# A change to a kernel

A Trainium2 kernel in raw Bass. Each change is traced through the code before it is run; then its result is given, and at the end why.

## The inputs

From the reference program:

~~~python
kernel_name = 'mk_xattn_ffn_d2_seqx_r8_2553f0'
~~~

The reference program's inputs, by name, type and shape:

~~~text
x: float32 [16, 64, 256]
ctx_512: float32 [16, 64, 64]
L0_ffn_router_w: float32 [8, 256]
L0_ffn_gate_w: float32 [8, 512, 256]
L0_ffn_up_w: float32 [8, 512, 256]
L0_ffn_down_w: float32 [8, 256, 512]
L1_xattn_Wq: float32 [2048, 256]
L1_xattn_w_kc_q: float32 [16, 128, 192]
L1_xattn_w_kc_kv: float32 [16, 128, 64]
L1_xattn_W_qr: float32 [16, 192, 64]
L1_xattn_W_kr: float32 [16, 64, 64]
L1_xattn_Wo: float32 [256, 2048]
L1_ffn_weight: float32 [256, 256]
L1_ffn_scale: float32 [256]
L1_ffn_expert_masks: float32 [32, 256, 256]
L1_ffn_router_w: float32 [32, 256]
~~~

## The kernel

This version passes the check below. Parts that the changes do not touch are left out, as marked.

~~~python
from contextlib import ExitStack
import numpy as np
import concourse.bass as bass
from concourse import mybir
F32, F32R, BF16, I32, U32 = mybir.dt.float32, mybir.dt.float32r, mybir.dt.bfloat16, mybir.dt.int32, mybir.dt.uint32
ALU, ACT, AX = mybir.AluOpType, mybir.ActivationFunctionType, mybir.AxisListType
P = 128
NT = 8
H = 256
S = 64
NPAIR = 16
NKV = 8
HD = 8
KVW = 2 * 2 * 4 * S
KV_TILE = KVW + 2 * NKV * 2 * (HD + 1)
EPS = 1e-5
# ... lines 17 to 24 stand in the diff
PACK = 4
B_BITS = 3
NPAIR_D = NE_D + NT - 1
NGROUP = 5
PAY = 2 * H
FIRST_ROWS = 5
NH = 16
NU = NH // 2
KD = 128
QD = 192
NUNIT = 6
F_W = 4 * H + 2 * QD + 2 * S
R_W = 2 * QD + P
FOLD_BANKS = ((7, 0, 1, 3),) + 3 * ((4, 5, 6, 7), (0, 1, 2, 3)) + ((4, 5, 6, 7),)
FOLD_SLOT = (7, 6, 0, 1, 2, 3, 4, 5)
MASKS_EACH = 4
UNITS = [(0, 0), (0, 1), (2, 0), (2, 1), (1, 0), (1, 1)]
SBUF_BASE, SBUF_END = 16512, 229344
C_IOTA, C_ROW, C_TILE, C_KCOS, C_KSIN, C_QCOS = 0, 128, 129, 137, 201, 265
C_W = C_QCOS + 3 * 2 * S
Q_SCALE = float(np.float32(1.0) / np.sqrt(np.float32(HD)))
class Chain:
    def __init__(self, eng, sem):
        self.eng, self.sem, self.base, self.n = eng, sem, 0, 0
    def __call__(self, ins):
        self.n += 1
        ins.then_inc(self.sem, 1)
        self.eng.wait_ge(self.sem, self.base + self.n)
    def enter(self, i, per):
        self.start = self.base + self.n
        self.base, self.n = self.start + i * per, 0
    def leave(self, trips, per):
        assert self.n == per, (self.n, per)
        self.base, self.n = self.start + trips * per, 0
class Routing:
    def __init__(self, sb, s, n_e, n_blk, choices):
# ... lines 61 to 64 left out
        self.top_i = sb(f"top_i{s}", [P, NT, 8], U32)
# ... lines 66 to 76 left out
        self.owner = sb(f"owner{s}", [P, n_blk], U32)
def build(nc, x, ctx_in, cst_in, sel_in, kv_in, router_w, ffn_w, fold_in,
          weight_t, scale, masks_t, router_dt, out):
    with ExitStack() as ctx:
        places = {}
        place = [SBUF_BASE]
        def sb(name, shape, dt=F32):
            n = int(np.prod(shape[1:])) * (2 if dt == BF16 else 4)
            at = place[0]
            place[0] = (at + n + 31) // 32 * 32
            places[name] = at
            return nc.alloc_sbuf_tensor_at(name, shape, dt, offset=at)
# ... lines 89 to 92 left out
        bank = [ctx.enter_context(nc.psum_tensor(f"bank{i}", [P, 512], F32)) for i in range(8)]
# ... lines 94 to 100 left out
        var = sb("var", [P, NT])
        half_bits = sb("half_bits", [P, NT], I32)
        rstd = sb("rstd", [P, NT])
        root_tmp = sb("root_tmp", [P, 2, NT])
        identf = sb("identf", [P, P])
        ones = sb("ones", [P, P])
        ones_b = sb("ones_b", [P, P], BF16)
        before = sb("before", [P, P], BF16)
        row_max = sb("row_max", [P, 4, NT])
        gate = sb("gate", [P, 2, NT])
        slot = sb("slot", [P, NBLK], U32)
        less_mean_q = sb("less_mean_q", [P, NT])
        kvr_place = place[0]
        kvr = sb("kvr", [P, NT, 2, S])
        rot = sb("rot", [P, 2 * NT, S])
        kvr2 = sb("kvr2", [P, 2 * NT, S])
        kvrT = sb("kvrT", [P, NT * P])
        b_place = place[0]
        raw = [sb(f"raw{i}", [P, 3, 4 * H]) for i in range(2)]
        w_sum = [sb(f"w_sum{i}", [P, 3]) for i in range(2)]
        w_sum2 = sb("w_sum2", [P, 3])
        magic = sb("magic", [P, 1])
        less_magic = sb("less_magic", [P, 1])
        w_rec = [sb(f"w_rec{i}", [P, 3]) for i in range(2)]
        w_mean = sb("w_mean", [P, NE, 3])
        W = sb("W", [P, NE, 3, 4 * H], BF16)
        r_raw = sb("r_raw", [NE, H])
        rT = sb("rT", [P, 2, NE])
        RB = Routing(sb, "_b", NE, NBLK, 2)
# ... lines 130 to 137 stand in the diff
        hs = [sb(f"hs{i}", [P, 6]) for i in range(4)]
        slot_part = sb("slot_part", [P, 2, NT, NBLK], BF16)
        slot_of = sb("slot_of", [P, 2, NBLK])
        spare = sb("spare", [P, NBLK])
        slot_f = sb("slot_f", [P, 2, NBLK])
        a_place = place[0]
        qn = [sb(f"qn{i}", [P, H]) for i in range(2)]
        rstd_q = sb("rstd_q", [P, NT])
        kv = sb("kv", [P, NT, KV_TILE])
        negsel = sb("negsel", [96, 4, 512], BF16)
        qT = [sb(f"qT{i}", [P, 2, P]) for i in range(2)]
        mx = sb("mx", [P, 4, 8])
        mx_rest = sb("mx_rest", [P, 32])
        mx_parts = sb("mx_parts", [P, 3, 32], BF16)
        mxT = [sb(f"mxT{i}", [96, P], BF16) for i in range(2)]
        pnat = [sb(f"pnat{i}", [P, 512]) for i in range(4)]
        pT = [sb(f"pT{i}", [P, 512]) for i in range(4)]
        o_sb = sb("o_sb", [P, 512])
        den_rec = sb("den_rec", [P, NPAIR, 2])
        att = sb("att", [P, H])
        raw.append(sb("raw2", [P, 3, 4 * H]))
        assert place[0] <= SBUF_END
        place[0] = a_place
        place[0] = a_place
        xq32 = sb("xq32", [P, NT, H])
        xrow = sb("xrow", [P, NT, XROW], BF16)
        xg = [sb(f"xg{i}", [P, XROW], BF16) for i in range(4)]
        xgT = [sb(f"xgT{i}", [P, H], BF16) for i in range(2)]
        relu = [sb(f"relu{i}", [P, FF]) for i in range(2)]
        hid = [sb(f"hid{i}", [P, FF]) for i in range(4)]
# ... lines 168 to 237 left out
        top_i_d = sb("top_i_d", [P, NT, 8], U32)
# ... lines 239 to 243 left out
        slot_u = sb("slot_u", [P, NT], U32)
        slot_lo = sb("slot_lo", [P, NT], U32)
        slot_block = sb("slot_block", [P, NT], U32)
# ... lines 247 to 252 left out
        pair_bi = sb("pair_bi", [P, 8 * NGROUP // PACK], U32)
# ... lines 254 to 257 left out
        owner_d = sb("owner_d", [P, NT], U32)
        final_at = sb("final_at", [P, NT - 1], U32)
# ... lines 260 to 277 left out
        x_rows = nc.dram_tensor("x_rows", (NT * P, XROW // 2), U32).ap()
# ... lines 279 to 291 left out
        dve_chain, pool_chain = sem("dve_chain"), sem("pool_chain")
# ... lines 293 to 298 left out
        gap_ready, gate_exp, hot_ready, counted = sem("gap_ready"), sem("gate_exp"), sem("hot_ready"), sem("counted")
        spots_ready, owner_summed, owner_ready = sem("spots_ready"), sem("owner_summed"), sem("owner_ready")
        block_e_ready = sem("block_e_ready")
        gathered = [sem(f"gathered{i}") for i in range(4)]
        xg_turned, xgT_ready, block_w_ready, gu_ready, hid_scaled = (sem(n) for n in ("xg_turned", "xgT_ready", "block_w_ready", "gu_ready", "hid_scaled"))
        h_scale_ready, relu_ready = sem("h_scale_ready"), sem("relu_ready")
        hid_done, runs_ready, h_turned, hT_ready, y_ready, y_copied = (sem(n) for n in ("hid_done", "runs_ready", "h_turned", "hT_ready", "y_ready", "y_copied"))
        y_stored = [sem(f"y_stored{i}") for i in range(2)]
        slot_parts_ready, slot_summed, slot_ready = (sem(n) for n in ("slot_parts_ready", "slot_summed", "slot_ready"))
        x2_ready, XNT_split = sem("x2_ready"), sem("XNT_split")
        scales_q_ready, XN_acted = sem("scales_q_ready"), sem("XN_acted")
        kv_rotated, kv_turned, kvrT_ready = sem("kv_rotated"), sem("kv_turned"), sem("kvrT_ready")
        f_loaded = [sem(f"f_loaded{u}") for u in range(NU)]
        A_split, A_copied, A_less, M_copied = sem("A_split"), sem("A_copied"), sem("A_less"), sem("M_copied")
        A_ready, A_done = (sem(n) for n in ("A_ready", "A_done"))
        V_done, M_ready, M_done = (sem(n) for n in ("V_done", "M_ready", "M_done"))
        q_ready, roped_ready, keyed, qrT_ready = (sem(n) for n in ("q_ready", "roped_ready", "keyed", "qrT_ready"))
        s_ready, s_less, s_exp, prob_ready = (sem(n) for n in ("s_ready", "s_less", "s_exp", "prob_ready"))
        prob_turned, probT_ready, c_ready, ctxT_ready = (sem(n) for n in ("prob_turned", "probT_ready", "c_ready", "ctxT_ready"))
        o_ready, x3_ready, pe_waited, first_half = sem("o_ready"), sem("x3_ready"), sem("pe_waited"), sem("first_half")
        d_loaded, wT_ready, WE_ready = (sem(n) for n in ("d_loaded", "wT_ready", "WE_ready"))
        rd_summed, rd_ready, x3_turned, xT_ready = (sem(n) for n in ("rd_summed", "rd_ready", "x3_turned", "xT_ready"))
        l_ready, l_copied, hot_d_ready, counted_d = (sem(n) for n in ("l_ready", "l_copied", "hot_d_ready", "counted_d"))
        scales_ready, l_summed, centred, x_tok_stored = (sem(n) for n in ("scales_ready", "l_summed", "centred", "x_tok_stored"))
        pairs_ready, one_hots_ready, one_hots_summed, owner_d_ready = (
            sem(n) for n in ("pairs_ready", "one_hots_ready", "one_hots_summed", "owner_d_ready"))
        var_ready, root_ready = sem("var_ready"), sem("root_ready")
        sorted_back = [sem(f"sorted_back{b}") for b in range(4, NT)]
        acc_cleared = sem("acc_cleared")
# ... lines 328 to 334 stand in the diff
            y, v, (a, b) = rstd[:, lo:hi], var[:, lo:hi], (root_tmp[:, i, lo:hi] for i in range(2))
            link(dve.tensor_scalar(half_bits[:, lo:hi], v.bitcast(I32), 1, None, ALU.arith_shift_right))
            link(dve.tensor_scalar(y.bitcast(I32), half_bits[:, lo:hi], -1.0, float(0x5F3759DF), ALU.mult, ALU.add))
            for _ in range(3):
                link(dve.tensor_tensor(a, y, y, ALU.mult))
                link(dve.scalar_tensor_tensor(b, a, -0.5, v, ALU.mult, ALU.mult))
                link(dve.scalar_tensor_tensor(y, b, 1.5, y, ALU.add, ALU.mult))
        def positions(dve, link, R, start, nth, B):
            n = R.choices * NT
            link(dve.tensor_tensor(R.base[:], R.base[:], start[:, None, :].to_broadcast([P, NT, R.n_e]), ALU.add))
            for k in range(R.choices):
                link(dve.tensor_tensor(R.picked[:], R.hot[:, k], R.base[:], ALU.mult))
                link(dve.tensor_reduce(R.pos[:, 0, k * NT:(k + 1) * NT], R.picked[:], AX.X, ALU.add))
            pos, lo, blk = (R.pos[:, i, :] for i in range(3))
            link(dve.tensor_copy(R.pos_i[:], pos))
            link(dve.tensor_scalar(R.pos_i[:], R.pos_i[:], 7, None, ALU.arith_shift_right))
            link(dve.tensor_copy(blk, R.pos_i[:]))
            link(dve.scalar_tensor_tensor(lo, blk, -float(P), pos, ALU.mult, ALU.add))
            link(dve.tensor_tensor(R.of_block[:, 0], blk[:, :, None].to_broadcast([P, n, R.n_blk]),
                                   cst[:, None, C_IOTA:C_IOTA + R.n_blk].to_broadcast([P, n, R.n_blk]), ALU.is_equal))
            for k in range(R.choices):
                c = slice(k * NT, (k + 1) * NT)
                dve.tensor_tensor(R.of_block[:, 1, c], R.of_block[:, 0, c],
                                  cst[:, C_TILE:C_TILE + NT, None].to_broadcast([P, NT, R.n_blk]), ALU.mult)
            dve.tensor_scalar(R.of_block[:, 2], R.of_block[:, 0], cst[:, C_ROW:C_ROW + 1], None, ALU.mult)
            dve.tensor_tensor(R.at_row[:], lo[:, :, None].to_broadcast([P, n, P]),
                              cst[:, None, C_IOTA:C_IOTA + P].to_broadcast([P, n, P]), ALU.is_equal).then_inc(spots_ready, 1)
            dve.wait_ge(owner_summed, nth)
            dve.tensor_copy(R.owner[:], B[:, 0:R.n_blk]).then_inc(owner_ready, 1)
# ... lines 364 to 403 left out
        def _(sp):
            def load_x(c):
                sp.dma_start(X[:, 2 * c:2 * c + 2, :], x.rearrange("(t p) d -> p t d", p=P)[:, 2 * c:2 * c + 2, :]).then_inc(rows_in[c], 16)
            def load_kv(t):
                sp.dma_start(kv[:, t, :], kv_in[t]).then_inc(kv_loaded[t % 4], 16)
            def load_expert(e):
                sp.dma_start(raw[e % 3][:].rearrange("p m n -> p (m n)"), ffn_w[e]).then_inc(raw_loaded[e % 3], 16)
            load_x(0)
            load_kv(0)
            sp.dma_start(negsel[:].bitcast(F32).rearrange("p a n -> p (a n)"), sel_in).then_inc(sel_loaded, 16)
            load_expert(0)
            for c in range(1, NT // 2):
                load_x(c)
            load_kv(1)
            load_expert(1)
            load_kv(2)
            load_expert(2)
            sp.dma_start(cst[:], cst_in).then_inc(cst_loaded, 16)
            sp.dma_start(ctx_sb[:].rearrange("p b d -> p (b d)"), ctx_in).then_inc(ctx_loaded, 16)
            sp.dma_start(r_raw[:], router_w).then_inc(r_loaded, 16)
            for e in range(3, NE):
                load_kv(e)
                sp.wait_ge(raw_used, e - 2)
                load_expert(e)
            def load_fold(u):
                sp.dma_start(folds[u][:], fold_in[u]).then_inc(f_loaded[u], 16)
            sp.wait_ge(raw_used, NE)
            load_fold(0)
            load_fold(5)
            sp.wait_ge(xrow_ready, 1)
            sp.dma_start(x_rows.rearrange("(t p) d -> p t d", p=P), xrow[:].bitcast(U32)).then_inc(xrow_stored, 16)
            sp.wait_ge(logits_ready, 1)
            sp.wait_ge(kvrT_ready, 2)
            sp.wait_ge(xrow_stored, 16)
            for n, u in enumerate((1, 2, 3, 4, 6)):
# ... lines 439 to 445 stand in the diff
                    sp.dma_start(yg[:, 2 * c:2 * c + 2, k, :], y_by_tile[:, k, 2 * c:2 * c + 2]).then_inc(rows_in[c], 16)
            sp.wait_ge(M_ready, 1)
            load_fold(NU - 1)
            sp.wait_ge(x2_ready, NT)
            sp.wait_ge(M_ready, 5)
            for dst, src in ((w_raw[:].rearrange("p k o -> p (k o)"), weight_t), (o_scale[:], scale), (rdT[:].rearrange("p k e -> p (k e)"), router_dt)):
                sp.dma_start(dst, src).then_inc(d_loaded, 16)
            for u in range(NU):
                sp.wait_ge(keyed, 2 * u + 4)
                lo = MASKS_EACH * FOLD_SLOT[u]
                hi = lo + MASKS_EACH
                sp.dma_start(WE[:, lo:hi], masks_t[lo:hi].rearrange("e p n -> p e n")).then_inc(f_loaded[u], 16)
            for t in range(NT):
                sp.wait_ge(centred, t + 1)
                sp.dma_start(x_tok[t * P:(t + 1) * P, :], pay[:, t, :]).then_inc(x_tok_stored, 16)
        @block.gpsimd
        def _(pool):
            link = Chain(pool, pool_chain)
            link(pool.memset(identf[:], 0.0))
            pool.affine_select(out=identf[:], in_=identf[:], compare_op=ALU.not_equal, fill=1.0, base=0,
                               pattern=[[-1, P]], channel_multiplier=1).then_inc(consts_built, 1)
            pool.memset(ones[:], 1.0).then_inc(consts_built, 1)
            link(pool.memset(ident[:], 0.0))
            pool.affine_select(out=ident[:], in_=ident[:], compare_op=ALU.not_equal, fill=1.0, base=0,
                               pattern=[[-1, P]], channel_multiplier=1).then_inc(consts_built, 1)
            pool.memset(ones_b[:], 1.0).then_inc(bconsts_built, 1)
            link(pool.memset(before[:], 0.0))
            pool.affine_select(out=before[:], in_=before[:], compare_op=ALU.is_ge, fill=1.0, base=0,
                               pattern=[[-1, P]], channel_multiplier=1).then_inc(bconsts_built, 1)
# ... lines 475 to 491 left out
            for j in range(NBLK + 8):
                if 7 <= j < NBLK + 7:
                    b = j - 7
                    pool.wait_ge(h_scale_ready, b + 1)
                    pool.tensor_scalar(hid[b % 4][:], hid[b % 4][:], hs[b % 4][:, 4:5], MAGIC, ALU.mult, ALU.add).then_inc(hid_scaled, 1)
                if 4 <= j < NBLK:
                    pool.wait_ge(xgT_ready, j - 2)
                    pool.wait_ge(gathered[j % 4], 16 * (j // 4))
                if j < NBLK:
                    pool.indirect_dma_start(out=xg[j % 4][:].bitcast(U32), out_offset=None, in_=x_rows,
                                            in_offset=bass.IndirectOffsetOnAxis(ap=RB.owner[:, j:j + 1], axis=0)).then_inc(gathered[j % 4], 16)
                if j == 8:
                    pool.wait_ge(slot_ready, 1)
                if j >= 8:
                    b = j - 8
                    pool.wait_ge(y_copied, b + 2)
                    pool.indirect_dma_start(out=y_rows, out_offset=bass.IndirectOffsetOnAxis(ap=slot[:, b:b + 1], axis=0),
                                            in_=y[b % 2][:], in_offset=None).then_inc(y_stored[b % 2], 16)
# ... lines 510 to 536 left out
        def _(pe):
# ... lines 538 to 645 left out
                                          XN[:, 2 * h + t, k * P:(k + 1) * P], identf[:])
                mm.then_inc(XN_turned, 1)
            pe.wait_ge(r_ready, 1)
            for t in range(NT):
                pe.wait_ge(XNT_ready, t // 2 + 1)
                for k in range(2):
                    mm = pe.matmul(bank[3][:, 64 + t * NE:64 + (t + 1) * NE], XNT[:, k, t * P:(t + 1) * P], rT[:, k, :],
                                   start=k == 0, stop=k == 1)
            mm.then_inc(logits_ready, 1)
            pe.wait_ge(hot_ready, 1)
            count(pe, RB.hot_b, NE, bank[4], counted)
            sort(pe, RB, bank[5], 1)
            pe.wait_ge(block_e_ready, 1)
            pe.wait_ge(owner_ready, 1)
            pe.sem_inc(h_turned, 2)
            def turn_rows(j, q, r):
                pe.wait_ge(gathered[r], 16 * q + 16)
                pe.wait_ge(xgT_ready, j + 1)
                for k in range(2):
                    mm = pe.transpose(bank[0].bitcast(BF16)[:, k * P:(k + 1) * P], xg[r][:, k * P:(k + 1) * P], ident[:])
                mm.then_inc(xg_turned, 1)
            def expert_of(j):
                return pe.value_load(block_ei[0:1, bass.ds(j, 1)], min_val=0, max_val=NE - 1)
            def run_of(i):
                return pe.value_load(run_e[0:1, bass.ds(i, 1)], min_val=0, max_val=(1 << 3 * RUN) - 1)
            def in_run(word, k):
                return (word >> (3 * k)) & (NE - 1)
            def gate_up(j, par, e):
                pe.wait_ge(xgT_ready, j + 2)
# ... lines 675 to 681 stand in the diff
                pe.wait_ge(hid_scaled, j + 1)
                for k in range(4):
                    mm = pe.transpose(bank[5][:, k * P:(k + 1) * P], hid[r][:, k * P:(k + 1) * P], identf[:])
                mm.then_inc(h_turned, 1)
            def down(j, par, e):
                pe.wait_ge(hT_ready, j + 2)
                pe.wait_ge(y_copied, j + 1)
                for k in range(4):
                    mm = pe.matmul(bank[6][:, 0:H], hidT[par][:, k * P:(k + 1) * P],
                                   W[:, bass.ds(e, 1), 2, k * H:(k + 1) * H].rearrange("p a o -> p (a o)"), start=k == 0, stop=k == 3)
                mm.then_inc(y_ready, 1)
            def fold_queries(u):
                pe.wait_ge(f_loaded[u], 16)
                for c in range(2):
                    at = bank[FOLD_BANKS[u][c]]
                    if u == 2:
                        pe.wait_ge(*((A_split, 2), (M_done, 1))[c])
                    elif u == 3:
                        pe.wait_ge(A_split, 3 + c)
                    elif u > 3:
                        pe.wait_ge(A_copied, 2 * (u - 4) + c + 1)
                    for h in range(2):
                        mm = pe.matmul(at[:, h * QD:(h + 1) * QD], f_wq[u][:, h, c * P:(c + 1) * P],
                                       f_kcq[u][:, h, :], start=True, stop=True)
                    mm.then_inc(A_ready, 1)
            def fold_values(u):
                at = bank[FOLD_BANKS[u][2]]
                if u >= 3:
                    pe.wait_ge(V_done, u - 1)
                if u == 3:
                    pe.wait_ge(M_done, 2)
                if u > 3:
                    pe.wait_ge(M_copied, 2 * (u - 3))
                for h in range(2):
                    pe.matmul(at[h * S:(h + 1) * S, 0:H], f_kv[u][:, h, :], f_wo[u][:, h, :], start=True, stop=True)
            def fold_keys(u):
                at = (bank[FOLD_BANKS[u][3]][:, 0:2 * P], bank[FOLD_BANKS[u][2]][:, 2 * P:4 * P])
                if u == 1:
                    pe.wait_ge(A_split, 1)
                elif u in (2, 3):
                    pe.wait_ge(M_done, u - 1)
                elif u > 3:
                    pe.wait_ge(M_copied, 2 * (u - 3) - 1)
                for c, (lo, n) in enumerate(((0, 64), (64, 128), (192, 64))):
                    k0 = 2 * QD + (64 if c == 2 else 0)
                    for r in range(2):
                        mm = pe.matmul(at[r][:, lo:lo + n], f_rot[u][r * S:(r + 1) * S, c * P:(c + 1) * P],
                                       f_rot[u][r * S:(r + 1) * S, k0:k0 + n], start=True, stop=True)
                mm.then_inc(M_ready, 1)
            for j in range(4):
                turn_rows(j, 0, j)
# ... lines 733 to 739 stand in the diff
                    e_up, e_down = in_run(word, r + 3), in_run(word, r)
                    turn_hidden(j, r)
# ... lines 742 to 754 stand in the diff
                    pe.wait_ge(hid_done, NBLK + 1)
                    fold_values(0)
            pe.sem_inc(keyed, 2)
            pe.sem_inc(s_ready, 1)
            pe.sem_inc(c_ready, 1)
            pe.wait_ge(y_copied, NBLK + 1)
            fold_keys(0)
            for u in range(1, NU):
                fold_queries(u)
                fold_values(u)
                fold_keys(u)
            def half(h, g):
                return h if g == 0 else 1 - h
            def place_of(h, b):
                return h if b % 2 == 0 else 1 - h
            def settle(mm, n):
                mm.then_inc(first_half, 1)
                pe.wait_ge(first_half, n)
                pe.sem_inc(pe_waited, 1)
            def split_ready(u):
                return (A_split, 2 * u + 2) if u < 2 else (A_less, u - 1)
            def keys_folded(u):
                return (M_done, u + 1) if u < 2 else (M_copied, 2 * (u - 1))
            def project(u, n):
                c, g = UNITS[n]
                if n == 0:
                    pe.wait_ge(*split_ready(u))
                pe.wait_ge(roped_ready, NUNIT * u + n + 1)
                if u == 0 and n == 1:
# ... lines 784 to 987 left out
        def _(act):
# ... lines 989 to 1013 left out
            def outputs(t):
                act.wait_ge(pv_ready, 2 * t + 2)
                if t:
                    act.wait_ge(o_turned, t)
                act.activation(o_sb[:], bank[6][:], ACT.Copy).then_inc(pv_read, 1)
# ... lines 1019 to 1025 left out
            for t in range(NT):
                for kvl in range(4):
                    exp(t, kvl)
                if t:
                    outputs(t - 1)
                over_mean(t)
                unturn_probs(t, 0)
                if t + 2 < NT:
                    queries(t + 2)
                for kvl in range(1, 4):
                    if t + 1 < NT:
                        magnitudes(t + 1, kvl - 1)
                    unturn_probs(t, kvl)
            outputs(NT - 1)
            act.wait_ge(kv_turned, 1)
            for h in range(2):
                act.activation(kvrT[:, h * 512:(h + 1) * 512], bank[h][:], ACT.Copy).then_inc(kvrT_ready, 1)
            act.wait_ge(r_turned, 1)
            act.activation(rT[:].rearrange("p k e -> p (k e)"), bank[3][:, 0:2 * NE], ACT.Copy).then_inc(r_ready, 1)
            for h in range(NT // 2):
                act.wait_ge(XN_turned, h + 1)
                act.activation(XNT[:, :, 2 * h * P:2 * (h + 1) * P], bank[4 + h % 4][:].rearrange("p (k n) -> p k n", k=2),
                               ACT.Copy).then_inc(XNT_ready, 1)
            act.wait_ge(xs_ready, 1)
            for t in range(NT):
                act.activation(xq32[:, t, :], XN[:, t, :], ACT.Identity, scale=row_max[:, 1, t:t + 1], bias=magic[:]).then_inc(xq_ready, 1)
            act.wait_ge(gap_ready, 1)
            act.activation(gate[:, 1, :], gate[:, 0, :], ACT.Exp).then_inc(gate_exp, 1)
            act.sem_inc(xgT_ready, 1)
            act.sem_inc(hT_ready, 1)
            act.sem_inc(y_copied, 1)
            def rows(j, par, r):
                act.wait_ge(xg_turned, j + 1)
                act.activation(hs[r][:, 0:1], xg[r][:, H:H + 2].bitcast(F32), ACT.Copy, scale=block_w[:, 0, bass.ds(j, 1)])
                act.activation(xgT[par][:], bank[0].bitcast(BF16)[:, 0:H], ACT.Copy).then_inc(xgT_ready, 1)
# ... lines 1061 to 1067 stand in the diff
            def outputs(j, h, par, r):
                act.wait_ge(y_ready, j + 1)
                if h:
                    act.wait_ge(y_stored[par], 16 * h)
                act.activation(y[par][:], bank[6][:, 0:H], ACT.Copy, scale=hs[r][:, 5:6]).then_inc(y_copied, 1)
            act.wait_ge(block_w_ready, 1)
            for j in range(4):
# ... lines 1075 to 1091 stand in the diff
            def fold(u):
                banks = [bank[i] for i in FOLD_BANKS[u]]
                for c in range(2):
                    act.wait_ge(A_ready, 2 * u + c + 1)
                    act.activation(AW_hi[u][:, c, :], banks[c][:, 0:2 * QD], ACT.Copy).then_inc(A_done, 1)
                if u >= 2:
                    for c in range(2):
                        act.activation(AW_full[u][:, c, :], banks[c][:, 0:2 * QD], ACT.Copy).then_inc(A_copied, 1)
                act.wait_ge(M_ready, u + 1)
                act.activation(VW[:, u, :], banks[2][:, 0:H], ACT.Copy).then_inc(V_done, 1)
                if u >= 2:
                    for r, keys in enumerate((banks[3][:, 0:2 * P], banks[2][:, 2 * P:4 * P])):
                        act.activation(MW[u][:, r, :], keys, ACT.Copy).then_inc(M_copied, 1)
            def exp(u, h):
                act.wait_ge(s_less, 2 * u + h + 5)
                act.activation(prob[:, :, h, :], prob[:, :, h, :], ACT.Exp).then_inc(s_exp, 1)
            def queries(u):
                for g in range(2):
                    act.wait_ge(keyed, 2 * u + g + 3)
                    act.wait_ge(s_ready, u + 1)
                    act.activation(qrT[:, g * 512:(g + 1) * 512], bank[2 + g][:], ACT.Copy).then_inc(qrT_ready, 1)
            def probs(u):
                for g in range(2):
                    act.wait_ge(prob_turned, 2 * u + g + 1)
                    act.wait_ge(c_ready, u + 1)
                    act.activation(probT[:, g * 512:(g + 1) * 512], bank[6 + g][:], ACT.Copy).then_inc(probT_ready, 1)
            def contexts(u):
                act.wait_ge(c_ready, u + 2)
                for g in range(2):
                    act.activation(ctxT[:, u, g * 512:(g + 1) * 512], bank[6 + g][:], ACT.Copy).then_inc(ctxT_ready, 1)
# ... lines 1122 to 1128 stand in the diff
                act.activation(XN[:, t, :], X[:, t, :], ACT.Identity, scale=rstd[:, t:t + 1], bias=less_mean_q[:, t:t + 1]).then_inc(XN_acted, 1)
            for h in range(NT // 2):
                act.wait_ge(XN_turned, NT // 2 + h + 1)
                act.activation(XNT_hi[:, :, 2 * h * P:2 * (h + 1) * P], bank[h][:].rearrange("p (k n) -> p k n", k=2),
                               ACT.Copy).then_inc(XNT_ready, 1)
            for u in range(NU):
                queries(u)
                if u:
                    probs(u - 1)
                exp(u, 0)
                if u:
                    contexts(u - 1)
                exp(u, 1)
            probs(NU - 1)
            contexts(NU - 1)
            def copy_x3(t):
                act.wait_ge(x3_turned, t + 1)
                if t >= 2:
                    act.wait_ge(l_ready, t - 1)
                act.activation(xT[t % 2][:], bank[4 + t % 2][:, 0:2 * P], ACT.Copy).then_inc(xT_ready, 1)
            def copy_logits(t):
                act.wait_ge(l_ready, t + 1)
                act.activation(l_d[:, t, :], bank[6][:, 0:NE_D], ACT.Copy).then_inc(l_copied, 1)
            for t in range(4):
                copy_x3(t)
                if t >= 1:
                    copy_logits(t - 1)
            copy_logits(3)
            for t in range(4, NT):
# ... lines 1158 to 1189 left out
        def _(dve):
# ... lines 1191 to 1320 left out
            link(dve.tensor_scalar(gate[:, 0, :], gate[:, 1, :], 1.0, None, ALU.add))
            link(dve.reciprocal(gate[:, 0, :], gate[:, 0, :]))
            link(dve.tensor_tensor(gate[:, 1, :], gate[:, 1, :], gate[:, 0, :], ALU.mult))
            dve.wait_ge(counted, 1)
            link(dve.tensor_copy(RB.base[:].rearrange("p t e -> p (t e)"), bank[4][:, 0:NT * NE]))
            link(dve.tensor_scalar(RB.counts_i[:, 0, :], bank[4][:, NT * NE:NT * NE + NE], float(P - 1), None, ALU.add))
            link(dve.tensor_scalar(RB.counts_i[:, 0, :], RB.counts_i[:, 0, :], 7, None, ALU.arith_shift_right))
            n_blocks, upto, start = (RB.counts[:, i, :] for i in range(3))
            link(dve.tensor_copy(n_blocks, RB.counts_i[:, 0, :]))
            link(dve.tensor_tensor_scan(upto, ones[:, 0:NE], n_blocks, 0.0, ALU.mult, ALU.add))
            link(dve.tensor_tensor(start, upto, n_blocks, ALU.subtract))
            link(dve.tensor_scalar(start, start, float(P), None, ALU.mult))
            positions(dve, link, RB, start, 1, bank[5])
            link(dve.tensor_tensor(below[:], upto[:, None, :].to_broadcast([P, NBLK, NE]),
                                   cst[:, C_IOTA:C_IOTA + NBLK, None].to_broadcast([P, NBLK, NE]), ALU.is_le))
            link(dve.tensor_reduce(block_e[:], below[:], AX.X, ALU.add))
            link(dve.tensor_scalar(block_e[:], block_e[:], float(NE - 1), None, ALU.min))
            dve.tensor_copy(block_ei[:], block_e[:]).then_inc(block_e_ready, 1)
            dve.wait_ge(slot_summed, 1)
            dve.tensor_scalar(slot_f[:, 0, :], bank[7][:, 0:NBLK], 0.0, cst[:, C_ROW:C_ROW + 1], ALU.is_ge, ALU.mult)
            link(dve.tensor_tensor(slot_f[:, 1, :], spare[:], bank[7][:, 0:NBLK], ALU.add))
            link(dve.tensor_tensor(slot_f[:, 1, :], slot_f[:, 1, :], slot_f[:, 0, :], ALU.add))
            dve.tensor_tensor(slot[:], slot_f[:, 1, :], bank[5][:, 0:NBLK], ALU.add).then_inc(slot_ready, 1)
            link(dve.tensor_tensor(w_prod[:, 0, :], w_mean[:, :, 0], w_mean[:, :, 0], ALU.mult))
            link(dve.tensor_tensor(w_prod[:, 0, :], w_prod[:, 0, :], w_mean[:, :, 1], ALU.mult))
            link(dve.tensor_scalar(w_prod[:, 1, :], w_mean[:, :, 2], 1.0 / QMAX, None, ALU.mult))
            link(dve.tensor_tensor(below[:], block_e[:, :, None].to_broadcast([P, NBLK, NE]),
                                   cst[:, None, C_IOTA:C_IOTA + NE].to_broadcast([P, NBLK, NE]), ALU.is_equal))
            for k in range(2):
# ... lines 1350 to 1356 stand in the diff
                so_far = run_part[:]
            dve.scalar_tensor_tensor(run_e[:], so_far, float(NE), block_e[:, 0:seventh:4], ALU.mult, ALU.add).then_inc(runs_ready, 1)
            dve.sem_inc(hid_done, 2)
            def hidden(j, r):
                par, h = r % 2, hs[r]
# ... lines 1362 to 1369 stand in the diff
                inverse = dve.reciprocal(h[:, 3:4], h[:, 2:3])
                dve.tensor_scalar(h[:, 5:6], h[:, 2:3], block_w[:, 1, bass.ds(j, 1)], None, ALU.mult)
                link(inverse)
# ... lines 1373 to 1383 stand in the diff
                banks = [bank[i] for i in FOLD_BANKS[u]]
                for c in range(2):
                    dve.wait_ge(A_done, 2 * u + c + 1)
                    dve.tensor_tensor(AW_lo[u][:, c, :], banks[c][:, 0:2 * QD], AW_hi[u][:, c, :].bitcast(F32),
                                      ALU.subtract).then_inc(A_split, 1)
                dve.wait_ge(M_ready, u + 1)
                dve.tensor_copy(MW[u][:, 0, :], banks[3][:, 0:2 * P])
                dve.wait_ge(V_done, u + 1)
                dve.tensor_copy(MW[u][:, 1, :], banks[2][:, 2 * P:4 * P]).then_inc(M_done, 1)
            def split_rest(u):
                dve.wait_ge(A_copied, 2 * (u - 2) + 2)
                dve.tensor_tensor(AW_lo[u][:], AW_full[u][:], AW_hi[u][:].bitcast(F32), ALU.subtract).then_inc(A_less, 1)
            def rope(u, n):
                c, g = UNITS[n]
                dve.wait_ge(q_ready, NUNIT * u + n + 1)
                dve.wait_ge(keyed, 2 * u + 2)
                src = bank[g][:].rearrange("p (b s) -> p b s", s=S)
                for r in range(2):
                    at = C_QCOS + (2 * c + r) * S
                    ins = dve.tensor_tensor(roped[n][:, r, :].rearrange("p (b s) -> p b s", s=S), src,
                                            cst[:, None, at:at + S].to_broadcast([P, 8, S]), ALU.mult)
                ins.then_inc(roped_ready, 1)
            def less_max(u, h):
                dve.wait_ge(s_ready, u + 2)
                if u:
                    dve.wait_ge(prob_turned, 2 * u)
                src = bank[4 + h][:].rearrange("p (t l) -> p t l", l=S)
                link(dve.tensor_reduce(s_stat[:, h, 0, :], src, AX.X, ALU.max))
                dve.tensor_tensor(prob[:, :, h, :], src, s_stat[:, h, 0, :, None].to_broadcast([P, NT, S]), ALU.subtract).then_inc(s_less, 1)
# ... lines 1413 to 1610 left out
    return np.repeat(one, S, axis=1).view(np.float32)
def context_rows(c):
    c = np.asarray(c)
    rows = c.reshape(NT, P, S).transpose(1, 0, 2)
    per_half = np.tile(c.transpose(1, 0, 2), (2, 1, 1))
    return np.concatenate([rows, per_half], axis=1).reshape(P, 3 * NT * S)
# ... lines 1617 to 1640 left out
    both = np.stack([qr, qr[:, :, :, ::-1]], axis=1).reshape(NU, P, 2 * QD)
# ... lines 1642 to 1649 left out
def kernel(**inputs):
# ... lines 1651 to 1654 left out
    inputs["L0_ffn_w"] = expert_weights(*(inputs[f"L0_ffn_{n}_w"] for n in ("gate", "up", "down")))
# ... lines 1656 to 1670 left out
~~~

## The check

Each version is built for the chip and then run in the instruction-level simulator with its race detector on. The run must end, and the outputs must be finite and agree with the reference within bounds. A version can fail by a data race, a semaphore race, a deadlock, NaN or inf, wrong values, a read of memory that it has not written, or a refusal by the build. The simulator fills memory that was never written with NaN and refuses most reads of bytes that still belong to an earlier tile. The race detector takes semaphore waits and drains, with what follows from them, as order. Queue order serves between TensorE's matmuls and transposes, except in the row-tile case below; on another engine it does not order a compute instruction's write after an earlier compute instruction's read, whatever the distance. It also counts as data races, when nothing orders them, two engines on one PSUM bank and 32-partition quadrant, reads included; two matmuls from different row tiles of one tiling mode into one bank and quadrant; and two Pool instructions in which different Q7 cores both read or both write the same 16 partitions, the cores being counted from each operand's start partition. A wait on an engine's compute instruction covers its earlier compute instructions. Most reads of SBUF or PSUM bytes last written under another tensor's name are refused, padding included.

## Change 1, to the kernel above

~~~diff
--- before.py
+++ after.py
@@ -17,8 +17,9 @@
 MAGIC = 1.5 * 2.0 ** 23
 NE = 8
 FF = 512
-NBLK = 24
+NBLK = 23
 RUN = 7
+ROUNDS = (NBLK - RUN) // 4
 XROW = 258
 QMAX = 127.0
 NE_D = 32
@@ -130,8 +131,8 @@
         below = sb("below", [P, NBLK, NE])
         block_e = sb("block_e", [P, NBLK])
         block_ei = sb("block_ei", [P, NBLK], U32)
-        run_part = sb("run_part", [P, NBLK // 4 - 1])
-        run_e = sb("run_e", [P, NBLK // 4 - 1], U32)
+        run_part = sb("run_part", [P, ROUNDS + 1])
+        run_e = sb("run_e", [P, ROUNDS + 1], U32)
         below2 = sb("below2", [P, NBLK, NE])
         block_w = sb("block_w", [P, 2, NBLK])
         w_prod = sb("w_prod", [P, 2, NE])
@@ -328,7 +329,7 @@
         dg_turned, dgT_ready, pT_ready, z_ready, z_added = (sem(n) for n in ("dg_turned", "dgT_ready", "pT_ready", "z_ready", "z_added"))
         block = ctx.enter_context(nc.Block())
         def rows_back(b):
-            return (gathered[b], 16 * (NBLK // 4) + 16) if b < 4 else (sorted_back[b - 4], 16)
+            return (gathered[b], 16 * len(range(b, NBLK, 4)) + 16) if b < 4 else (sorted_back[b - 4], 16)
         def row(a, t):
             return a[:, bass.ds(t, 1), :].rearrange("p a d -> p (a d)")
         def inverse_root(dve, link, lo=0, hi=NT):
@@ -439,7 +440,7 @@
                 sp.wait_ge(xgT_ready, 7 + 3 * n)
                 load_fold(u)
             for par in range(2):
-                sp.wait_ge(y_stored[par], 16 * (NBLK // 2))
+                sp.wait_ge(y_stored[par], 16 * len(range(par, NBLK, 2)))
             y_by_tile = y_rows[0:2 * NT * P].rearrange("(k t p) d -> p k t d", k=2, p=P)
             for c in range(NT // 2):
                 for k in range(2):
@@ -675,7 +676,7 @@
                 pe.wait_ge(hid_done, j + 1)
                 for k in range(2):
                     for m in range(2):
-                        mm = pe.matmul(bank[1 + 2 * m + par][:], xgT[par][:, k * P:(k + 1) * P],
+                        mm = pe.matmul(bank[2 + 2 * m - par][:], xgT[par][:, k * P:(k + 1) * P],
                                        W[:, bass.ds(e, 1), m, k * FF:(k + 1) * FF].rearrange("p a i -> p (a i)"), start=k == 0, stop=k == 1)
                 mm.then_inc(gu_ready, 1)
             def turn_hidden(j, r):
@@ -733,7 +734,7 @@
                 if j:
                     gate_up(j - 1, (j - 1) % 2, expert_of(j - 1))
             pe.wait_ge(runs_ready, 1)
-            with pe.Fori(0, NBLK // 4 - 1) as i:
+            with pe.Fori(0, ROUNDS) as i:
                 word = run_of(i)
                 for r in range(4):
                     j = 4 * i + r
@@ -742,13 +743,15 @@
                     turn_rows(j + 4, i + 1, r)
                     gate_up(j + 3, (r + 1) % 2, e_up)
                     down(j, r % 2, e_down)
-            word, last = run_of(NBLK // 4 - 2), expert_of(NBLK - 1)
-            for j in range(NBLK - 4, NBLK):
-                e_down = in_run(word, j - NBLK + 8) if j < NBLK - 1 else last
+            word = run_of(ROUNDS)
+            for k in range(RUN):
+                j = 4 * ROUNDS + k
                 turn_hidden(j, j % 4)
+                if j + 4 < NBLK:
+                    turn_rows(j + 4, ROUNDS + 1 + k // 4, j % 4)
                 if j + 3 < NBLK:
-                    gate_up(j + 3, (j + 1) % 2, last)
-                down(j, j % 2, e_down)
+                    gate_up(j + 3, (j + 3) % 2, in_run(word, k + 3))
+                down(j, j % 2, in_run(word, k))
                 if j == NBLK - 4:
                     fold_queries(0)
                 if j == NBLK - 3:
@@ -1061,7 +1064,7 @@
             def relus(j, par):
                 act.wait_ge(gu_ready, j + 1)
                 act.wait_ge(hid_done, j + 1)
-                act.activation(relu[par][:], bank[1 + par][:], ACT.Relu).then_inc(relu_ready, 1)
+                act.activation(relu[par][:], bank[2 - par][:], ACT.Relu).then_inc(relu_ready, 1)
             def hidden_rows(j, par):
                 act.wait_ge(h_turned, j + 3)
                 act.activation(hidT[par][:], bank[5][:], ACT.Identity, bias=less_magic[:]).then_inc(hT_ready, 1)
@@ -1075,17 +1078,12 @@
                 rows(j, j % 2, j)
                 if j:
                     relus(j - 1, (j - 1) % 2)
-            for i in range(NBLK // 4 - 1):
-                for r in range(4):
-                    j = 4 * i + r
-                    hidden_rows(j, r % 2)
-                    rows(j + 4, r % 2, r)
-                    relus(j + 3, (r + 1) % 2)
-                    outputs(j, 2 * i + r // 2, r % 2, r)
-            for j in range(NBLK - 4, NBLK):
+            for j in range(NBLK):
                 hidden_rows(j, j % 2)
+                if j + 4 < NBLK:
+                    rows(j + 4, j % 2, j % 4)
                 if j + 3 < NBLK:
-                    relus(j + 3, (j + 1) % 2)
+                    relus(j + 3, (j + 3) % 2)
                 outputs(j, j // 2, j % 2, j % 4)
             act.sem_inc(qrT_ready, 2)
             act.sem_inc(ctxT_ready, 2)
@@ -1122,7 +1120,7 @@
             for u in range(NU):
                 if u == NU - 2:
                     for par in range(2):
-                        act.wait_ge(y_stored[par], 16 * (NBLK // 2))
+                        act.wait_ge(y_stored[par], 16 * len(range(par, NBLK, 2)))
                 fold(u)
             act.wait_ge(scales_q_ready, 1)
             for t in range(NT // 2, NT):
@@ -1350,7 +1348,7 @@
                 link(dve.tensor_tensor(below2[:], below[:], w_prod[:, k:k + 1, :].to_broadcast([P, NBLK, NE]), ALU.mult))
                 link(dve.tensor_reduce(block_w[:, k, :], below2[:], AX.X, ALU.add))
             dve.sem_inc(block_w_ready, 1)
-            seventh = 4 * (NBLK // 4 - 2) + 1
+            seventh = 4 * ROUNDS + 1
             so_far = block_e[:, RUN - 1:RUN - 1 + seventh:4]
             for k in range(RUN - 2, 0, -1):
                 link(dve.scalar_tensor_tensor(run_part[:], so_far, float(NE), block_e[:, k:k + seventh:4], ALU.mult, ALU.add))
@@ -1362,8 +1360,8 @@
                 if not isinstance(j, int) or j >= 4:
                     dve.wait_ge(h_turned, j - 1)
                 dve.wait_ge(relu_ready, j + 1)
-                link(dve.scalar_tensor_tensor(hid[r][:], bank[1 + par][:], 0.0, relu[par][:], ALU.max, ALU.mult))
-                dve.tensor_tensor(hid[r][:], hid[r][:], bank[3 + par][:], ALU.mult).then_inc(hid_done, 1)
+                link(dve.scalar_tensor_tensor(hid[r][:], bank[2 - par][:], 0.0, relu[par][:], ALU.max, ALU.mult))
+                dve.tensor_tensor(hid[r][:], hid[r][:], bank[4 - par][:], ALU.mult).then_inc(hid_done, 1)
                 dve.wait_ge(hid_done, j + 3)
                 link(dve.tensor_reduce(h[:, 1:2], hid[r][:], AX.X, ALU.max, apply_absolute_value=True))
                 link(dve.tensor_scalar(h[:, 2:3], h[:, 1:2], h[:, 0:1], EPS, ALU.mult, ALU.max))
@@ -1373,11 +1371,13 @@
                 dve.tensor_scalar(h[:, 4:5], h[:, 3:4], h[:, 0:1], QMAX, ALU.mult, ALU.mult).then_inc(h_scale_ready, 1)
             for j in range(4):
                 hidden(j, j)
-            with dve.Fori(1, NBLK // 4) as i:
+            with dve.Fori(1, ROUNDS + 1) as i:
                 link.enter(i - 1, 16)
                 for r in range(4):
                     hidden(4 * i + r, r)
-                link.leave(NBLK // 4 - 1, 16)
+                link.leave(ROUNDS, 16)
+            for j in range(4 * ROUNDS + 4, NBLK):
+                hidden(j, j % 4)
             dve.sem_inc(roped_ready, 2)
             dve.sem_inc(s_less, 4)
             def fold(u):
~~~

### Trace

1. Hunks in order.
 - Constants: NBLK 24→23, new ROUNDS = (23-7)//4 = 4.
 - `run_part`, `run_e` width becomes ROUNDS+1 = 5.
 - `rows_back` thresholds on `gathered[b]`.
 - SP's final `y_stored` waits.
 - `gate_up` banks: `bank[2 + 2*m - par]`.
 - PE loop: Fori over ROUNDS, then a 7-block tail using `run_of(ROUNDS)`, `turn_rows`, `gate_up`, `down`.
 - ACT `relus` reads `bank[2 - par]`.
 - ACT's main loop becomes one loop over 23 blocks.
 - ACT's `y_stored` waits before `fold(NU-2)`.
 - `seventh` = 4*ROUNDS+1.
 - DVE `hidden` reads `bank[2-par]`, `bank[4-par]`.
 - DVE Fori(1, 5), `link.leave(4, 16)`, unrolled tail over blocks 20 to 22.

2. Are 23 blocks enough? Two choices for 8*128 tokens give 2048 rows over 8 experts. The sum of ceil(c/128) is at most floor((2048 + 8*127)/128) = floor(3064/128) = 23. No live row can fall into a block 23. `block_e` is clamped by `float(NE - 1)`, so empty blocks still name a legal expert.

3. Does the packed word cover the blocks? The old width was 24//4-1 = 5, the new one is also 5. `seventh` was 17 and is 17. `block_e[:, 6:23:4]` gives 6,10,14,18,22, all inside 23 columns. `block_e[:, 0:17:4]` gives 0,4,8,12,16. Word i therefore holds blocks 4i to 4i+6, 21 bits, below 2^24 and exact in fp32. Word 4 holds 16 to 22, and index 4 is inside `run_e`. The first word of the tail is read after `runs_ready`. No gap.

4. PE trips. Prologue: rows 0 to 3, gate_up 0 to 2. Fori i=0..3: j = 0..15, rows 4..19, gate_up 3..18, down 0..15. Tail k=0..6: j=16..22. `turn_rows(j + 4, ROUNDS + 1 + k // 4, j % 4)` runs for k=0,1,2, blocks 20,21,22, q=5, r=0,1,2. It waits `gathered[r]` >= 96. Pool gathers into xg[0] for blocks 0,4,8,12,16,20, six increments, 96; the same for r=1 and r=2. k=2 ends the condition, so gathered[3], with five gathers (80), is never asked for 96 by `turn_rows`. Every block gets each stage once.

5. Parities. gate_up(j+3) takes par `(j + 3) % 2`, the same as block parity; the loop form `(r + 1) % 2` agrees. down takes j % 2. Even blocks use banks 2 and 4, odd blocks 1 and 3. ACT reads gate from `bank[2 - par]`, DVE reads gate from `bank[2 - par]` and up from `bank[4 - par]`. All three engines map alike.

6. Is reuse of the swapped banks ordered? gate_up(j) waits `hid_done` >= j+1. hid_done starts with 2 and hidden(j) raises it to j+3, so j+1 means hidden(j-2) finished its reads of the same two banks, and it followed relus(j-2) through `relu_ready`. For the first use, gate_up(0) now writes 2 and 4, gate_up(1) writes 1 and 3. Bank 4's counts are read by DVE in linked ops before `dve.sem_inc(hid_done, 2)`, and logits, counts and kvrT copies precede ACT's `xgT_ready` increments. The first-use swap is ordered by the same two waits.

7. Why was the mapping swapped, and does the end match? `fold_values(0)` writes FOLD_BANKS[0][2] = bank 1 at j = 20 after `hid_done` >= 24, meaning hidden(21). Block 21 is odd, so it used banks 1 and 3; block 22, still running, uses 2 and 4. Bank 1 is free. Without the swap block 22 would have held bank 1, so the swap carries this order.

8. Could that wait hang? hidden(21) needs relus(21), issued by ACT at its j=18, which needs gate_up(21) (PE at j=18) and hid_done 22 (hidden(19)). hidden(21) needs `h_turned` >= 20, turn_hidden(17). PE has issued all of these before j=20. It closes.

9. `fold_queries(0)` at j=19 writes banks 7 and 0. Bank 0's last reader is ACT rows(22). gate_up(22), issued just before at j=19, waits `xgT_ready` >= 24; one initial increment and 23 rows make 24 with rows(22). Ordered. Later `pe.wait_ge(y_copied, NBLK + 1)` = 24 is one plus 23 outputs, reachable, and implies DVE and ACT are past banks 2 to 6. `fold_keys(0)` on bank 3 and `fold_queries(1)` on 4, 5 follow it.

10. ACT loop. hidden_rows(j), rows(j+4) to j=18, relus(j+3) to j=19, outputs(j) with h=j//2: the order of the old loop. xgT[par] is rewritten by rows(j+4) after relus(j+2) in the previous trip saw gu_ready j+3. hidT[par] is rewritten after outputs(j-2) saw y_ready. For j=22, par 0, h=11: `y_stored[0]` >= 176, stores of blocks 0..20, eleven. Good.

11. DVE loop. Fori i=1..4 covers 4..19. Each hidden has four link calls: the scalar_tensor_tensor, the reduce, the tensor_scalar and `link(inverse)`, so 16 per trip. `link.leave(4, 16)` puts the base at start+64, and trip 3 began at start+48. The tail's 12 links continue from there. hidden(20) waits h_turned 19, turn_hidden(16), issued at PE k=0.

12. Final counts. Even blocks: 12, y_stored[0] 192. Odd: 11, 176. `len(range(par, NBLK, 2))` gives 12 and 11. Old 16*11 for both would have been short for par 0; the new expression is exact. `rows_back`: len for b=0,1,2 is 6, for b=3 is 5, plus one later gather. Pool's own loop to NBLK+8 = 31 scales b=22 at j=29 and stores b=22 at j=30. SP's fold waits reach 7+12 = 19 <= 24.

13. Layout. Buffers only shrink: `below` 768→736 bytes, `slot` still rounds to 96. Odd-width bf16 rows of 46 bytes stay element aligned, which the Trainium skill's SBUF page states as the rule for operand starts. The overlay declarations and the fill of `spare` are in omitted lines, so any dependence there cannot be tested.

14. Forecast. No printed count or bank is left inconsistent. The riskiest access is `fold_values(0)` on bank 1 while block 22 is in flight, closed by `pe.wait_ge(hid_done, NBLK + 1)` together with the `2 - par` mapping. Remaining doubt is the omitted NBLK uses. The version should pass.

Verdict before the run: it passes the check (chance of passing: 85 in 100).

### Result

The version passed the check. It also gave the right result on a Trainium2 chip.

## Why change 1 passed

A near version failed with a data race:

~~~text
PsumBankConflict: PSUM bank conflict (core 0): PE WRITE(bank1) and the earlier DVE READ(bank1) both use PSUM bank 1, partitions 0-31, and nothing orders them: the earlier instruction is DVE instruction #481 and engine PE is only synchronized with DVE instructions through #475.
[cut]
~~~

From that version to this one:

~~~diff
--- before.py
+++ after.py
@@ -677,5 +677,5 @@
                 for k in range(2):
                     for m in range(2):
-                        mm = pe.matmul(bank[1 + 2 * m + par][:], xgT[par][:, k * P:(k + 1) * P],
+                        mm = pe.matmul(bank[2 + 2 * m - par][:], xgT[par][:, k * P:(k + 1) * P],
                                        W[:, bass.ds(e, 1), m, k * FF:(k + 1) * FF].rearrange("p a i -> p (a i)"), start=k == 0, stop=k == 1)
                 mm.then_inc(gu_ready, 1)
@@ -1065,5 +1065,5 @@
                 act.wait_ge(gu_ready, j + 1)
                 act.wait_ge(hid_done, j + 1)
-                act.activation(relu[par][:], bank[1 + par][:], ACT.Relu).then_inc(relu_ready, 1)
+                act.activation(relu[par][:], bank[2 - par][:], ACT.Relu).then_inc(relu_ready, 1)
             def hidden_rows(j, par):
                 act.wait_ge(h_turned, j + 3)
@@ -1361,6 +1361,6 @@
                     dve.wait_ge(h_turned, j - 1)
                 dve.wait_ge(relu_ready, j + 1)
-                link(dve.scalar_tensor_tensor(hid[r][:], bank[1 + par][:], 0.0, relu[par][:], ALU.max, ALU.mult))
-                dve.tensor_tensor(hid[r][:], hid[r][:], bank[3 + par][:], ALU.mult).then_inc(hid_done, 1)
+                link(dve.scalar_tensor_tensor(hid[r][:], bank[2 - par][:], 0.0, relu[par][:], ALU.max, ALU.mult))
+                dve.tensor_tensor(hid[r][:], hid[r][:], bank[4 - par][:], ALU.mult).then_inc(hid_done, 1)
                 dve.wait_ge(hid_done, j + 3)
                 link(dve.tensor_reduce(h[:, 1:2], hid[r][:], AX.X, ALU.max, apply_absolute_value=True))
~~~

The tightest place is `fold_values(0)`, issued by PE at block 20 when j equals `NBLK - 3`. `FOLD_BANKS[0]` sends it to bank 1. Before it stands `pe.wait_ge(hid_done, NBLK + 1)`, now 24. `hid_done` starts at 2 and `hidden(j)` raises it to j + 3, so 24 covers block 21 and not block 22. With 23 blocks the last one is even. Under `bank[2 + 2 * m - par]`, with `bank[2 - par]` and `bank[4 - par]` in the readers, it uses banks 2 and 4, so bank 1 is free once block 21 is done.

The near version kept `1 + par`, which puts block 22 on banks 1 and 3. Its message reports a PE write and a DVE read on bank 1, with PE synchronized only through #475. The printed body of `hidden` has seven DVE instructions. From the `hid_done` instruction of block 21 to the first read of block 22 is six, which is 475 to 481. The pair is therefore likely `fold_values(0)` against that `scalar_tensor_tensor`.

The rule, from the check and the message, is that two engines on one PSUM bank and quadrant need an order. The Trainium skill's PSUM page says such a collision is a hardware error.

The trace in hindsight. The forecast was right. Step 7 decided it: wait value 24, block 21 finished, block 22 on banks 2 and 4. It also predicted the near version's fault. One part of step 6 is loose: "logits, counts and kvrT copies precede ACT's `xgT_ready` increments". The counts in bank 4 are read by DVE, `link(dve.tensor_copy(RB.base[:]...` and the line after it, and ACT's initial `act.sem_inc(xgT_ready, 1)` is not held behind them by any printed wait. The increment that `gate_up(0)` waits for is: it needs `xgT_ready` >= 2, which `rows(0)` gives after `act.wait_ge(block_w_ready, 1)`, and DVE raises `block_w_ready` after those linked reads. `dve.sem_inc(hid_done, 2)` covers them too, as the same step also says. No logits copy on ACT is printed ahead of those increments. The other numbers recount correctly, among them 23 blocks, `gathered` 96 and 80, `y_stored` 192 and 176, and links 16 per trip. Step 13's doubt about left-out lines is settled by the pass, and for results on the chip by the chip run.

To carry over. When a change alters the parity of a block count, recompute which ping-pong PSUM banks the last block holds, and compare them with the bank the next phase writes under a wait that covers only the block before the last.
